# A change to a kernel

A Trainium2 kernel in raw Bass. Each change is traced through the code before it is run; then its result is given, and at the end why.

## The inputs

From the reference program:

~~~python
kernel_name = 'mk_decoder_postln_d1_seqx_r8_e80d7c'
~~~

The reference program's inputs, by name, type and shape:

~~~text
x: float32 [8, 256, 128]
ctx_1024: float32 [8, 256, 128]
L0_attn_ln_scale: float32 [128]
L0_attn_ln_bias: float32 [128]
L0_attn_qkv_kernel: float32 [128, 3, 1024]
L0_attn_out_kernel: float32 [1024, 128]
L0_xattn_Wq: float32 [128, 128]
L0_xattn_Wk: float32 [128, 128]
L0_xattn_Wv: float32 [128, 128]
L0_xattn_gru_wih: float32 [384, 128]
L0_xattn_gru_whh: float32 [384, 128]
L0_xattn_gru_bih: float32 [384]
L0_xattn_gru_bhh: float32 [384]
L0_xattn_slot_norm_w: float32 [128]
L0_xattn_input_norm_w: float32 [128]
L0_ffn_w_g: float32 [128, 8]
L0_ffn_c_fc: float32 [8, 128, 512]
L0_ffn_c_proj: float32 [8, 512, 128]
~~~

## The kernel

This version passes the check below. Parts that the changes do not touch are left out, as marked.

~~~python
from contextlib import ExitStack
import concourse.bass as bass
from concourse import mybir
F32 = mybir.dt.float32
BF16 = mybir.dt.bfloat16
I32 = mybir.dt.int32
U32 = mybir.dt.uint32
ALU = mybir.AluOpType
ACT = mybir.ActivationFunctionType
AX = mybir.AxisListType
P = 128
B8 = 8
S, B, D = 8, 256, 128
N = S * B
T = N // P
H, DH = 16, 64
HP = H // 2
SG = 4
GL = T // SG
# ... lines 20 to 22 left out
CAP = int(TOPK * 1.25 * N / E)
CAP += CAP % 2
CT = CAP // P
# ... lines 26 to 30 left out
LN_EPS, RMS_EPS, SUM_EPS, OUT_EPS = 1e-6, 1e-6, 1e-6, 1e-5
def build(nc, x, ctx_in, ln_scale, ln_bias, qkv_w, out_w, Wq, Wk, Wv, wih, whh, bih, bhh,
          slot_w, input_w, w_g, c_fc, c_proj, out):
    with ExitStack() as ctx:
        def sb(name, shape, dt=F32):
            return ctx.enter_context(nc.sbuf_tensor(name, shape, dt))
        def sem(name):
            return ctx.enter_context(nc.semaphore(name))
        ps = ctx.enter_context(nc.psum_tensor("ps", [P, 8, 512], F32))
        xg = sb("xg", [P, T, D])
        ctx_t = sb("ctx_t", [P, T, D])
        wqkv = sb("wqkv", [P, 3 * H * DH])
        wo = sb("wo", [P, HP, D])
        x1T = sb("x1T", [P, N])
        x1n = sb("x1n", [P, T, D])
# ... lines 46 to 48 left out
        ident = sb("ident", [P, P])
# ... lines 50 to 52 left out
        before = sb("before", [P, P], BF16)
        zeros = sb("zeros", [P, 8 * D])
        lnv = sb("lnv", [P, 8])
        st = sb("st", [P, T, 6])
        mv = sb("mv", [P, T, 2])
        var = sb("var", [P, T])
        rs = sb("rs", [P, T])
        rt = sb("rt", [P, T])
        xn = sb("xn", [P, GL, D])
        lnT = sb("lnT", [P, GL * P])
        pool_a = sb("pool_a", [P, HP * 512])
        pool_k = sb("pool_k", [P, HP * GL * 2 * P])
# ... lines 65 to 67 left out
        kz = pool_k[:, :].rearrange("p (h g z n) -> p h g z n", h=HP, g=GL, z=2)
# ... lines 69 to 75 left out
        ctxT = sb("ctxT", [P, HP, P])
        w_nat = sb("w_nat", [P, 9, D])
        w_kq = sb("w_kq", [P, D])
        w_v = sb("w_v", [P, D])
# ... lines 80 to 87 stand in the diff
        cfc = sb("cfc", [P, 2, F])
        cpr = sb("cpr", [P, 2, FC, D])
        c_st = sb("c_st", [P, T, 6])
        c_mv = sb("c_mv", [P, T, 2])
# ... lines 92 to 98 stand in the diff
            at[0] += n
            assert at[0] <= pool.shape[1], at[0]
            return pool[:, at[0] - n:at[0]]
        e_m = carve(pool_k, 1024).rearrange("p (r m k) -> p r m k", r=2, m=2)
        vr = carve(pool_k, 4 * (D + 1)).rearrange("p (r m d) -> p r m d", r=2, m=2)
        upd = carve(pool_k, 512).rearrange("p (r t d) -> p r t d", r=2, t=2)
        updT = carve(pool_k, 512).rearrange("p (r n) -> p r n", r=2)
        trz = carve(pool_k, 1024).rearrange("p (r t d) -> p r t d", r=2, t=2)
        new = carve(pool_k, 512).rearrange("p (r t d) -> p r t d", r=2, t=2)
        sn = carve(pool_k, 512).rearrange("p (r t d) -> p r t d", r=2, t=2)
        tmp = carve(pool_k, 256).rearrange("p (t d) -> p t d", t=2)
        tmp2 = carve(pool_k, 256).rearrange("p (t d) -> p t d", t=2)
        sq_out = carve(pool_k, 256)
        n_mx = sb("n_mx", [P, 2, 2])
        den = sb("den", [P, 2, 2])
        r_sum = sb("r_sum", [P, 2])
        x2 = pool_v[:, 0:T * D].rearrange("p (t c) -> p t c", t=T)
        hot_lo = pool_p[:, :].rearrange("p (q l) -> p q l", l=P)
        hot_hi = pool_a[:, :].rearrange("p (q l) -> p q l", l=P)
        at[0] = 0
        xe = carve(pool_k, 2 * CAP).rearrange("p (r j c) -> p r j c", r=2, j=CT)
        xeT = carve(pool_k, 2 * CAP).rearrange("p (r n) -> p r n", r=2)
        hT = carve(pool_k, 2 * FC * CAP).rearrange("p (r f n) -> p r f n", r=2, f=FC)
        eo = pool_a[:, 0:2 * CAP].rearrange("p (r j d) -> p r j d", r=2, j=CT)
        tile_hot = pool_v[:, T * D:T * D + TOPK * T * NT].rearrange("p (q l) -> p q l", l=NT)
        part = [xg, ctx_t]
        row_i = sb("row_i", [P, TOPK * T], I32)
# ... lines 126 to 155 left out
        slot = sb("slot", [P, TOPK * T])
        keep = sb("keep", [P, TOPK * T])
        slot_i = sb("slot_i", [P, TOPK * T], I32)
# ... lines 159 to 164 stand in the diff
        xn_ready = sem("xn_ready")
        b0_full, b0_free = sem("b0_full"), sem("b0_free")
        b1_full, b1_free_dve, b1_free_act = sem("b1_full"), sem("b1_free_dve"), sem("b1_free_act")
        o_full, o_free = sem("o_full"), sem("o_free")
        s_full0, s_full1, s_free0, s_free1 = sem("s_full0"), sem("s_full1"), sem("s_free0"), sem("s_free1")
        shifted, exped, probs, spread = sem("shifted"), sem("exped"), sem("probs"), sem("spread")
        pv0, pv1, ctx0, ctx1 = sem("pv0"), sem("pv1"), sem("ctx0"), sem("ctx1")
        ld_small, ld_bias, ld_in = sem("ld_small"), sem("ld_bias"), sem("ld_in")
        turned_w, w_done_dve, w_done_act = sem("turned_w"), sem("w_done_dve"), sem("w_done_act")
        c_scaled, c_rs = sem("c_scaled"), sem("c_rs")
        cT_full, cT_free, kq_full, kq_free, v_full, v_free = (sem(n) for n in ("cT_full", "cT_free", "kq_full", "kq_free", "v_full", "v_free"))
        x1_ready, x1T_full, x1T_free, h0_full, h0_free, x1n_ready = (sem(n) for n in (
            "x1_ready", "x1T_full", "x1T_free", "h0_full", "h0_free", "x1n_ready"))
        (sn_ready, t12_full, snh_ready, sB_full, negmax, exB, vr_ready, u_full, upd_ready, t3_full, updT_ready,
         g_full, rz_ready, npre_ready, new_ready, h_ready) = (sem(n) for n in (
             "sn_ready", "t12_full", "snh_ready", "sB_full", "negmax", "exB", "vr_ready", "u_full", "upd_ready",
             "t3_full", "updT_ready", "g_full", "rz_ready", "npre_ready", "new_ready", "h_ready"))
        r_zeroed, x2_stored, padded, row_done, wt_done, table_full, dst_ready, src_ready = (sem(n) for n in (
            "r_zeroed", "x2_stored", "padded", "row_done", "wt_done", "table_full", "dst_ready", "src_ready"))
        lo_ready, hi_ready, idx_ready = sem("lo_ready"), sem("hi_ready"), sem("idx_ready")
        x2_ready, x2T_full, x2T_free, lg_full = (sem(n) for n in ("x2_ready", "x2T_full", "x2T_free", "lg_full"))
        hot_ready, rank_full, top_ready, expt_ready = (sem(n) for n in (
            "hot_ready", "rank_full", "top_ready", "expt_ready"))
        ld_xe0, ld_xe1, ld_we0, ld_we1 = (sem(n) for n in ("ld_xe0", "ld_xe1", "ld_we0", "ld_we1"))
        ld_xe, ld_we = [ld_xe0, ld_xe1], [ld_we0, ld_we1]
        xeT_full, xeT_free, fc_full, gelu_done, pr_full, eo_ready, returned0, returned1 = (sem(n) for n in (
            "xeT_full", "xeT_free", "fc_full", "gelu_done", "pr_full", "eo_ready", "returned0", "returned1"))
        returned = [returned0, returned1]
        ld_part = [sem(f"ld_part{q}") for q in range(4)]
        y_ready = sem("y_ready")
        stored = sem("stored")
# ... lines 196 to 198 left out
        def b0_item(sg, k):
            return B0_ITEMS * sg + k
        def b1_item(sg, k):
            return B1_ITEMS * sg + k
# ... lines 203 to 208 stand in the diff
            def load_tokens(g0, g1, loaded):
                for g in range(g0, g1):
                    sp.dma_start(xg[:, g, :], x[:, g * 16:(g + 1) * 16, :].rearrange("s l c -> l s c")
# ... lines 212 to 216 left out
            sp.dma_start(ctx_t[:, :, :], ctx_in.rearrange("s (t p) c -> p (s t) c", p=P)).then_inc(ld_ctx, 16)
            for k, w in enumerate((Wq, Wk, Wv)):
                sp.dma_start(w_nat[:, k, :], w).then_inc(ld_small, 16)
            sp.dma_start(w_nat[:, 3:6, :], wih.rearrange("(g p) c -> p g c", p=P)).then_inc(ld_small, 16)
            sp.dma_start(w_nat[:, 6:9, :], whh.rearrange("(g p) c -> p g c", p=P)).then_inc(ld_small, 16)
            for k in range(3):
                sp.dma_start(b_rows[k:k + 1, 0, :], bih.rearrange("(a n) -> a n", a=1)).then_inc(ld_bias, 16)
                sp.dma_start(b_rows[k:k + 1, 1, :], bhh.rearrange("(a n) -> a n", a=1)).then_inc(ld_bias, 16)
            sp.dma_start(wg[:, :], w_g).then_inc(ld_bias, 16)
# ... lines 226 to 236 left out
            for half in range(2):
                sp.wait_ge(x2_ready, 2 * half + 2)
                sp.dma_start(x2_rows[half * N // 2:(half + 1) * N // 2, :].rearrange("(t p) c -> p t c", p=P),
                             x2[:, half * T // 2:(half + 1) * T // 2, :]).then_inc(x2_stored, 16)
# ... lines 241 to 255 left out
        def _(pool):
            pool.memset(ident[:, :], 0.0).then_inc(consts, 1)
            pool.memset(full_mask[:, :], 0.0).then_inc(consts, 1)
            pool.wait_ge(consts, 2)
            pool.affine_select(out=ident[:, :], in_=ident[:, :], compare_op=ALU.not_equal, fill=1.0,
                               base=0, pattern=[[-1, P]], channel_multiplier=1).then_inc(consts, 1)
            pool.affine_select(out=full_mask[:, :], in_=full_mask[:, :], compare_op=ALU.is_ge, fill=OFF,
                               base=0, pattern=[[-1, P]], channel_multiplier=1).then_inc(consts, 1)
            pool.wait_ge(consts, 4)
            cols = full_mask[:, :].rearrange("p (a s) -> p a s", s=S)
            pool.affine_select(out=cols, in_=cols, compare_op=ALU.is_ge, fill=OFF,
                               base=S - 1, pattern=[[S, P // S], [0, S]], channel_multiplier=-1).then_inc(consts, 1)
# ... lines 268 to 270 left out
            pool.memset(ones_b[:, :], 1.0).then_inc(consts, 1)
            pool.memset(before[:, :], 1.0).then_inc(consts, 1)
            pool.memset(bias[:, :], 0.0).then_inc(consts, 1)
            pool.memset(seg[:, :, :], 1.0).then_inc(consts, 1)
            pool.wait_ge(consts, 9)
            pool.affine_select(out=before[:, :], in_=before[:, :], compare_op=ALU.is_gt, fill=0.0,
                               base=0, pattern=[[1, P]], channel_multiplier=-1).then_inc(consts, 1)
            pool.memset(seg[:, :, 0:1], 0.0).then_inc(consts, 1)
# ... lines 279 to 291 stand in the diff
            pool.tensor_tensor(hot_hi[:, :, 0:NT], tile_hot, row_f[:, :].unsqueeze(2).to_broadcast([P, TOPK * T, NT]),
                               ALU.mult).then_inc(row_done, 1)
            def fetch(e, r):
                if e >= 2:
                    pool.wait_ge(xeT_full, e - 1)
                for j in range(CT):
                    c = e * CT + j
                    pool.indirect_dma_start(xe[:, r, j, :], None, x2_rows[:, :],
                                            bass.IndirectOffsetOnAxis(t_src[:, c:c + 1], 0),
                                            bounds_check=N - 1, oob_is_err=False).then_inc(ld_xe[r], 16)
# ... lines 302 to 312 left out
            pool.wait_ge(r_zeroed, 16 * TOPK * N // (P * 8))
# ... lines 314 to 319 left out
        def _(pe):
            def turn_tokens(sg):
                pe.wait_ge(xn_ready, sg + 1)
                wait(pe, b0_free, b0_item(sg, 0))
# ... lines 324 to 326 left out
            def project(sg):
                for hp in range(HP):
                    pe.wait_ge(b0_free, b0_item(sg, 1 + hp))
                    pe.matmul(ps[:, 0, :], wqkv[:, hp * P:(hp + 1) * P], lnT[:, :], start=True, stop=True
                              ).then_inc(b0_full, 1)
                    wait(pe, b1_free_dve, b1_item(sg, hp))
                    wait(pe, b1_free_act, HP * sg + hp)
                    pe.matmul(ps[:, 1, :], wqkv[:, (HP + hp) * P:(HP + hp + 1) * P], lnT[:, :],
                              start=True, stop=True).then_inc(b1_full, 1)
            def values(sg):
                for g in range(GL):
                    pe.wait_ge(b0_free, b0_item(sg, 1 + HP + g))
                    pe.matmul(ps[:, 0, :], lnT[:, g * P:(g + 1) * P], wqkv[:, 2 * H * DH:2 * H * DH + 512],
                              start=True, stop=True).then_inc(b0_full, 1)
                    pe.wait_ge(b1_free_dve, b1_item(sg, HP + g))
# ... lines 342 to 345 left out
            def scores(sg, first, g):
                n = GL * sg + g
                if g == 0:
                    pe.wait_ge(b0_free, b0_item(sg, 1 + HP))
                    pe.wait_ge(b1_free_dve, b1_item(sg, HP))
                    pe.wait_ge(b1_free_act, HP * sg + HP)
                for half in range(2):
                    if not (first and g == 0):
                        pe.wait_ge(s_free1 if half else s_free0, n)
                    for k in range(4):
                        hp = 4 * half + k
# ... lines 357 to 359 left out
                    last.then_inc(s_full1 if half else s_full0, 1)
            def weigh(sg, g, first):
                n = GL * sg + g
                pe.wait_ge(spread, n + 1)
                pe.wait_ge(b0_free, b0_item(sg, 2 + HP + g))
                pe.wait_ge(b1_free_dve, b1_item(sg, HP + 1 + g))
                for half in range(2):
                    if not (first and g == 0):
                        pe.wait_ge(ctx1 if half else ctx0, n)
                        if half == 1:
                            pe.wait_ge(o_free, n)
                    for hd in range(8 * half, 8 * half + 8):
                        lo = (hd % 2) * DH
                        last = pe.matmul(ps[lo:lo + DH, 6 + half, (hd // 2 % 4) * P:(hd // 2 % 4 + 1) * P],
                                         v[:, g, hd * DH:(hd + 1) * DH], pbd[:, g % 2, hd, :],
                                         start=True, stop=True)
                    last.then_inc(pv1 if half else pv0, 1)
            def output(n):
                pe.wait_ge(ld_wo, 16)
                pe.wait_ge(ctx0, n + 1)
                pe.wait_ge(ctx1, n + 1)
                for hp in range(HP):
                    last = pe.matmul(ps[:, 7, 0:P], ctxT[:, hp, :], wo[:, hp, :], start=(hp == 0), stop=(hp == HP - 1))
                last.then_inc(o_full, 1)
            def supergroup(sg, first, final):
                project(sg)
                if not first:
                    weigh(sg - 1, 2, False)
                scores(sg, first, 0)
                if not first:
                    output(GL * sg - 2)
                    weigh(sg - 1, 3, False)
                scores(sg, first, 1)
                if not first:
                    output(GL * sg - 1)
# ... lines 395 to 406 stand in the diff
            pe.wait_ge(zeroed, 4)
            supergroup(0, True, False)
# ... lines 409 to 458 stand in the diff
                wait(pe, snh_ready, n)
                for t in range(2):
                    pe.transpose(ps[:, 0, t * P:(t + 1) * P], sn[:, b % 2, t, :], ident[:, :])
                for t in range(2):
                    last = pe.transpose(ps[:, 0, (2 + t) * P:(3 + t) * P], h[:, 2 * b + t, :], ident[:, :])
# ... lines 464 to 486 left out
            def gates(n, b):
                pe.wait_ge(updT_ready, n + 1)
                wait(pe, npre_ready, n - 1)
                for t in range(2):
                    bank = ps[:, 4 + 2 * (b % 2) + t, :]
                    pe.matmul(bank, ones_b[:, :], bias[:, :], start=True, stop=False)
                    pe.matmul(bank[:, 0:3 * D], updT[:, b % 2, t * P:(t + 1) * P], w_ih[:, :], start=False, stop=False)
                    last = pe.matmul(bank[:, D:4 * D], snh[:, b % 4, 256 + t * P:256 + (t + 1) * P], w_hh[:, :],
                                     start=False, stop=True)
                last.then_inc(g_full, 1)
            def step(n, k):
# ... lines 498 to 501 left out
                if 0 <= k + 2 < BLOCKS:
                    score_slots(n + 2, (k + 2) % 8)
                if 0 <= k + 1 < BLOCKS:
# ... lines 505 to 513 stand in the diff
                for k in range(3, 11):
                    step(8 * it + k, k)
            for k in range(8 * (ITERS - 1) + 3, BLOCKS):
                step(k, k)
            for q in range(4):
                pe.wait_ge(x2_ready, q + 1)
                for k in range(4):
                    last = pe.transpose(ps[:, q, k * P:(k + 1) * P], x2[:, 4 * q + k, :], ident[:, :])
# ... lines 522 to 542 left out
            def turn_expert(pair, r, e):
                pe.wait_ge(ld_xe[r], 16 * CT * pair + 16 * CT)
                wait(pe, xeT_free, e)
                for j in range(CT):
                    bank, col = divmod(j * P, 512)
# ... lines 548 to 559 left out
            def reduce_expert(e, r):
                pe.wait_ge(gelu_done, FC * e + FC)
                wait(pe, eo_ready, e)
                for j in range(CT):
                    bank, col = divmod(j * P, 512)
# ... lines 565 to 581 left out
        def _(dve):
            links = [0]
            def link(ins, base=None):
# ... lines 585 to 594 stand in the diff
            def stats(g0, g1, src, eps):
                if src is not None:
                    for g in range(g0, g1):
                        last = dve.bn_stats(st[:, g, :], src[:, g, :])
                    link(last)
                for g in range(g0, g1):
                    last = dve.bn_aggr(mv[:, g, :], st[:, g, :])
                link(last)
                link(dve.tensor_scalar(var[:, g0:g1], mv[:, g0:g1, 1], eps, None, ALU.add))
                rsqrt(None, var[:, g0:g1], rs[:, g0:g1], rt[:, g0:g1])
            def normalise_in(sg):
                wait(dve, b0_full, b0_item(sg - 1, 1))
# ... lines 607 to 612 left out
            def key_low(sg, hp):
                dve.wait_ge(b1_full, b1_item(sg, hp) + 1)
                dve.tensor_copy(kz[0:DH, hp, :, 0, :], ps[0:DH, 1, :].rearrange("p (g n) -> p g n", g=GL)
                                ).then_inc(b1_free_dve, 1)
            def value_high(sg, g):
                dve.wait_ge(b1_full, b1_item(sg, HP + g) + 1)
                dve.tensor_copy(v[:, g, 512:1024], ps[:, 1, :]).then_inc(b1_free_dve, 1)
            def diagonal(n, g, base):
                dve.wait_ge(s_full0, n + 1)
                src = ps[:, 2:4, :].rearrange("p b (h k) -> p (b h) k", h=4)
# ... lines 623 to 626 left out
                last.then_inc(s_free0, 1)
            def mask_high(n, g, base):
                dve.wait_ge(s_free1, n + 1)
                hi = sc[:, g % 2, 8:16, :]
                link(dve.tensor_tensor(hi, hi, mask[:, :].unsqueeze(1).to_broadcast([P, 8, QB]), ALU.add), base)
            def shift(n, g, base):
                link(dve.tensor_reduce(mx[:, :], sc[:, g % 2, :, :], AX.X, ALU.max), base)
                dve.tensor_tensor(sc[:, g % 2, :, :], sc[:, g % 2, :, :],
                                  mx[:, :].unsqueeze(2).to_broadcast([P, H, QB]), ALU.subtract).then_inc(shifted, 1)
            def divide(n, g, base):
# ... lines 637 to 639 left out
                link(dve.tensor_tensor(pc[:, g % 2, :, :], pc[:, g % 2, :, :],
                                       sm[:, :].unsqueeze(2).to_broadcast([P, H, QB]), ALU.mult), base)
# ... lines 642 to 648 left out
                dve.tensor_copy(ctxT[:, 4:8, :], ps[:, 7, :].rearrange("p (h n) -> p h n", h=4)).then_inc(ctx1, 1)
            def residual(n):
                dve.wait_ge(o_full, n + 1)
                row = xg[:, n, :]
# ... lines 653 to 658 stand in the diff
                    if first and hp < 6:
                        if hp == 0:
                            dve.wait_ge(ld_x_rest, 16 * (T - GL))
                        for g in (GL + 2 * hp, GL + 2 * hp + 1):
                            dve.bn_stats(st[:, g, :], xg[:, g, :])
                    if not first:
                        if hp == 0:
                            residual(GL * sg - 3)
                        if hp == 2:
# ... lines 668 to 673 stand in the diff
                    context_high(GL * sg - 2)
                diagonal(GL * sg, 0, base)
                mask_high(GL * sg, 0, base)
                if not first:
                    residual(GL * sg - 2)
                shift(GL * sg, 0, base)
                divide(GL * sg, 0, base)
                turn_blocks(GL * sg, 0, not first)
                if not first:
# ... lines 683 to 686 left out
                if not first:
                    residual(GL * sg - 1)
# ... lines 689 to 691 left out
                turn_blocks(GL * sg + 1, 1, not first)
                if not final:
                    normalise_in(sg + 1)
# ... lines 695 to 708 stand in the diff
                shift(GL * sg + 3, 3, base)
            dve.memset(kz[DH:P, :, :, 0, :], 0.0).then_inc(zeroed, 1)
            dve.wait_ge(ld_x, 16 * GL)
            stats(0, GL, xg, LN_EPS)
            normalise_in(0)
            dve.wait_ge(consts, 5)
# ... lines 715 to 721 left out
            with dve.Fori(1, SG - 1) as sg:
                supergroup(sg, False, False, sg * PER - PER)
                assert links[0] - done == PER, links[0] - done
            links[0] = done + PER * (SG - 2)
            supergroup(SG - 1, False, True, None)
            residual(T - 3)
            divide(T - 1, 3, None)
# ... lines 729 to 781 stand in the diff
            def normalise_slots(n, b):
                wait(dve, t12_full, n - 1)
                dve.tensor_tensor(sn[:, b % 2, :, :], h[:, 2 * b:2 * b + 2, :],
                                  r_h[:, 2 * b:2 * b + 2].unsqueeze(2).to_broadcast([P, 2, D]), ALU.mult
# ... lines 786 to 791 left out
            def scale_values(n, b, base):
# ... lines 793 to 795 left out
                dve.tensor_tensor(vr[:, b % 2, :, 0:D], vp[:, 2 * b:2 * b + 2, :],
                                  vr[:, b % 2, :, D:D + 1].to_broadcast([P, 2, D]), ALU.mult).then_inc(vr_ready, 1)
            def scale_updates(n, b, base):
# ... lines 799 to 803 left out
                dve.tensor_tensor(upd[:, b % 2, :, :], u[:, :, 0:D], r_sum[:, :].unsqueeze(2).to_broadcast([P, 2, D]),
                                  ALU.mult).then_inc(upd_ready, 1)
            def candidate(n, b, base):
                dve.wait_ge(rz_ready, n + 1)
                g = ps[:, 4 + 2 * (b % 2):6 + 2 * (b % 2), :]
                link(dve.scalar_tensor_tensor(tmp, trz[:, b % 2, :, 0:D], 1.0, g[:, :, 3 * D:4 * D], ALU.add, ALU.mult), base)
                dve.scalar_tensor_tensor(new[:, b % 2, :, :], tmp, 0.5, g[:, :, 0:D], ALU.mult, ALU.add
                                         ).then_inc(npre_ready, 1)
            def blend(n, b, base, final):
                dve.wait_ge(new_ready, n + 1)
                hb = h[:, 2 * b:2 * b + 2, :]
                nb = new[:, b % 2, :, :]
                link(dve.tensor_tensor(tmp2, hb, nb, ALU.subtract), base)
                link(dve.scalar_tensor_tensor(tmp2, trz[:, b % 2, :, D:2 * D], 1.0, tmp2, ALU.add, ALU.mult), base)
# ... lines 818 to 829 stand in the diff
                        b = (k - 1) % 8
                        slot_scale(2 * (b - 3), 2 * b + 2, base)
                if 0 <= k + 1 < BLOCKS:
                    scale_updates(n + 1, (k + 1) % 8, base)
                if 0 <= k + 2 < BLOCKS:
# ... lines 835 to 843 stand in the diff
            done = links[0]
            PER_IT = 8 * (2 + 2 + 1 + 1 + 1) + 2 * 12
            with dve.Fori(0, ITERS - 1) as it:
# ... lines 847 to 914 left out
            for k in range(TOPK):
                half = slice(k * T, (k + 1) * T)
# ... lines 917 to 925 left out
            dve.scalar_tensor_tensor(t_dst[:, :], t_row[:, :], -1.0, t_tmp2[:, :], ALU.add, ALU.add).then_inc(dst_ready, 1)
            def take_batch(e, r):
                dve.wait_ge(xeT_full, e + 1)
                src = ps[:, 0:2, :].rearrange("p b n -> p (b n)")[:, 0:CAP]
                dve.tensor_copy(xeT[:, r, :], src).then_inc(xeT_free, 1)
            def weigh_output(pair, e, r, reuse):
# ... lines 932 to 934 left out
                src = ps[:, 6:8, :].rearrange("p b n -> p (b n)")[:, 0:CAP].rearrange("p (j d) -> p j d", j=CT)
# ... lines 936 to 949 left out
            for q in range(4):
                g0, g1 = 4 * q, 4 * q + 4
# ... lines 952 to 961 left out
        def _(act):
            def turned(sg):
                act.wait_ge(b0_full, b0_item(sg, 0) + 1)
                act.activation(lnT[:, :], ps[:, 0, :], ACT.Identity, bias=lnv[:, 1:2], scale=lnv[:, 0:1]
                               ).then_inc(b0_free, 1)
            def query(sg, hp):
                act.wait_ge(b0_full, b0_item(sg, 1 + hp) + 1)
                act.activation(qT[:, hp, :], ps[:, 0, :], ACT.Copy).then_inc(b0_free, 1)
            def key_high(sg, hp):
                act.wait_ge(b1_full, b1_item(sg, hp) + 1)
                act.activation(kz[DH:P, hp, :, 1, :], ps[DH:P, 1, :].rearrange("p (g n) -> p g n", g=GL), ACT.Copy
                               ).then_inc(b1_free_act, 1)
            def value_low(sg, g):
                act.wait_ge(b0_full, b0_item(sg, 1 + HP + g) + 1)
                act.activation(v[:, g, 0:512], ps[:, 0, :], ACT.Copy).then_inc(b0_free, 1)
            def diagonal(n, g, reuse):
# ... lines 978 to 980 left out
                src = ps[:, 4:6, :].rearrange("p b (h k) -> p (b h) k", h=4)
# ... lines 982 to 984 left out
                last.then_inc(s_free1, 1)
# ... lines 986 to 1000 left out
            def context_low(n):
                act.wait_ge(pv0, n + 1)
                act.activation(ctxT[:, 0:4, :], ps[:, 6, :].rearrange("p (h n) -> p h n", h=4), ACT.Copy
                               ).then_inc(ctx0, 1)
            def supergroup(sg, first, final):
# ... lines 1006 to 1020 left out
                diagonal(GL * sg + 1, 1, not first)
                value_low(sg, 0)
                value_low(sg, 1)
                exponent(GL * sg + 1, 1, not first)
                value_low(sg, 2)
                value_low(sg, 3)
                context_low(GL * sg)
                expand(GL * sg + 1, 1, not first)
                diagonal(GL * sg + 2, 2, True)
                if not final:
                    turned(sg + 1)
# ... lines 1032 to 1037 stand in the diff
            act.dma_start(lnv[:, 0:1], ln_scale.rearrange("(p a) -> p a", a=1)).then_inc(ld_vec, 16)
            act.dma_start(lnv[:, 1:2], ln_bias.rearrange("(p a) -> p a", a=1)).then_inc(ld_vec, 16)
            act.wait_ge(ld_in, 32)
            act.activation(lnv[:, 4:5], lnv[:, 2:3], ACT.Copy, scale=float(D) ** -0.5).then_inc(w_done_act, 1)
            act.wait_ge(ld_vec, 32)
            turned(0)
            act.wait_ge(zeroed, 4)
            supergroup(0, True, False)
# ... lines 1046 to 1074 stand in the diff
            def exponents(n, b):
                act.wait_ge(negmax, n + 1)
                wait(act, u_full, n - 1)
                wait(act, vr_ready, n - 1)
                for m in range(2):
                    last = act.activation(e_m[:, b % 2, m, :], ps[:, 1, m * 256:(m + 1) * 256], ACT.Exp,
                                          bias=n_mx[:, b % 2, m:m + 1], accum_out=den[:, b % 2, m:m + 1])
                last.then_inc(exB, 1)
            def keep_updates(n, b):
                act.wait_ge(t3_full, n + 1)
                act.activation(updT[:, b % 2, :], ps[:, 3, 0:256], ACT.Copy).then_inc(updT_ready, 1)
# ... lines 1086 to 1111 left out
            for q in range(4):
                act.wait_ge(x2T_full, q + 1)
                act.activation(x1T[:, 512 * q:512 * q + 512], ps[:, q, :], ACT.Copy).then_inc(x2T_free, 1)
            act.wait_ge(top_ready, 1)
            act.activation(expt[:, :, :], top[:, :, :], ACT.Exp).then_inc(expt_ready, 1)
            def gelu(pair, r, e):
                for f in range(FC):
# ... lines 1119 to 1121 left out
                    src = ps[:, b0:b0 + 2, :].rearrange("p b n -> p (b n)")[:, 0:CAP]
                    act.activation(hT[:, r, f, :], src, ACT.Gelu).then_inc(gelu_done, 1)
# ... lines 1124 to 1147 left out
~~~

## The check

Each version is built for the chip and then run in the instruction-level simulator with its race detector on. The run must end, and the outputs must be finite and agree with the reference within bounds. A version can fail by a data race, a semaphore race, a deadlock, NaN or inf, wrong values, a read of memory that it has not written, or a refusal by the build. The simulator fills memory that was never written with NaN and refuses most reads of bytes that still belong to an earlier tile.

## Change 1, to the kernel above

~~~diff
--- before.py
+++ after.py
@@ -80,8 +80,11 @@
         w_ih = sb("w_ih", [P, 3 * D])
         w_hh = sb("w_hh", [P, 3 * D])
         b_rows = sb("b_rows", [3, 2, 3 * D])
+        b_one = b_rows[:, :, :].rearrange("p a n -> p (a n)")[:, 0:4 * D]
         b_sum = sb("b_sum", [3, 4 * D])
         b_part = sb("b_part", [3, 4 * D])
+        c_var = sb("c_var", [P, T])
+        c_rt = sb("c_rt", [P, T])
         b_cut = sb("b_cut", [3, 4 * D], BF16)
         bias = sb("bias", [P, 4 * D], BF16)
         wg = sb("wg", [P, E])
@@ -92,7 +95,7 @@
         c_r = sb("c_r", [P, T])
         sq = sb("sq", [P, T])
         r_h = sb("r_h", [P, T])
-        cT = pool_a[:, 0:N]
+        cT = x1T[:, :]
         snh = pool_a[:, N:N + 4 * 512].rearrange("p (r n) -> p r n", r=4)
         at = [0]
         def carve(pool, n):
@@ -159,6 +162,8 @@
         x2_rows = nc.dram_tensor("x2_rows", [N, D], F32, kind="Internal").ap()
         results = nc.dram_tensor("results", [TOPK * N, D], F32, kind="Internal").ap()
         ld_x, ld_x_rest, ld_ctx, ld_w, ld_wo, ld_vec = (sem(n) for n in ("ld_x", "ld_x_rest", "ld_ctx", "ld_w", "ld_wo", "ld_vec"))
+        pool_link = sem("pool_link")
+        biases = sem("biases")
         consts = sem("consts")
         zeroed = sem("zeroed")
         dve_link = sem("dve_link")
@@ -203,6 +208,8 @@
         def wait(eng, s, value):
             if not (isinstance(value, int) and value <= 0):
                 eng.wait_ge(s, value)
+        def quarter(tiles, j):
+            return tiles[:, 8 * (j % 2) + j // 2:8 * (j % 2) + j // 2 + 7:2, :]
         BLOCKS = ITERS * B8
         @block.sync
         def _(sp):
@@ -279,13 +286,30 @@
             pool.iota(iota_i[:, :], pattern=[[1, E]], base=0, channel_multiplier=0).then_inc(consts, 1)
             pool.iota(row_i[:, :], pattern=[[P, TOPK * T]], base=1, channel_multiplier=1).then_inc(consts, 1)
             pool.iota(iota_pi[:, :], pattern=[[1, P]], base=0, channel_multiplier=0).then_inc(consts, 1)
+            def link(count, ins):
+                ins.then_inc(pool_link, 1)
+                pool.wait_ge(pool_link, count)
+            pool.wait_ge(ld_bias, 112)
+            pool.tensor_copy(b_sum[:, 0:D], b_rows[:, 0, 2 * D:3 * D]).then_inc(pool_link, 1)
+            pool.tensor_tensor(b_sum[:, D:3 * D], b_rows[:, 0, 0:2 * D], b_rows[:, 1, 0:2 * D], ALU.add).then_inc(pool_link, 1)
+            link(3, pool.tensor_copy(b_sum[:, 3 * D:4 * D], b_rows[:, 1, 2 * D:3 * D]))
+            link(4, pool.tensor_copy(b_cut[:, :], b_sum[:, :]))
+            pool.wait_ge(consts, 14)
+            link(5, pool.tensor_scalar(b_part[:, :], b_cut[:, :], ident[0:3, 0:1], None, ALU.mult))
+            for k in (1, 2):
+                link(4 * k + 2, pool.tensor_tensor(b_sum[:, :], b_sum[:, :], b_cut[:, :], ALU.subtract))
+                link(4 * k + 3, pool.tensor_copy(b_cut[:, :], b_sum[:, :]))
+                link(4 * k + 4, pool.tensor_scalar(b_one[:, :], b_cut[:, :], ident[0:3, k:k + 1], None, ALU.mult))
+                link(4 * k + 5, pool.tensor_tensor(b_part[:, :], b_part[:, :], b_one[:, :], ALU.add))
+            pool.tensor_copy(bias[0:3, :], b_part[:, :]).then_inc(biases, 1)
             pool.wait_ge(c_rs, 1)
             for g in range(4):
                 rows4 = ctx_t[:, 4 * g:4 * g + 4, :]
                 pool.tensor_tensor(rows4, rows4, c_r[:, 4 * g:4 * g + 4].unsqueeze(2).to_broadcast([P, 4, D]), ALU.mult
                                    ).then_inc(c_scaled, 1)
-            pool.wait_ge(h0_free, 4)
-            pool.tensor_copy(x1n[:, :, :], h[:, :, :]).then_inc(x1n_ready, 1)
+            for j in range(4):
+                pool.wait_ge(h0_free, j + 1)
+                pool.tensor_copy(quarter(x1n, j), quarter(h, j)).then_inc(x1n_ready, 1)
             pool.wait_ge(h_ready, BLOCKS)
             pool.memset(hot_hi[:, :, 2 * NT:P], 0.0).then_inc(padded, 1)
             pool.wait_ge(hi_ready, 1)
@@ -395,12 +419,44 @@
                 values(sg)
                 weigh(sg, 0, first)
                 scores(sg, first, 2)
-                if not final:
+                if final:
+                    turn_weights()
+                else:
                     turn_tokens(sg + 1)
                 output(GL * sg)
                 weigh(sg, 1, first)
                 scores(sg, first, 3)
                 output(GL * sg + 1)
+            def turn_weights():
+                pe.wait_ge(ld_small, 16 * 5)
+                pe.wait_ge(b0_free, b0_item(SG, 0))
+                pe.matmul(ps[:, 0, 0:P], w_nat[:, 1, :], w_nat[:, 0, :], start=True, stop=True)
+                for k in range(2, 5):
+                    last = pe.transpose(ps[:, 0, (k - 1) * P:k * P], w_nat[:, k, :], ident[:, :])
+                last.then_inc(turned_w, 1)
+                pe.wait_ge(b1_free_dve, b1_item(SG, 0))
+                for k in range(5, 9):
+                    last = pe.transpose(ps[:, 1, (k - 5) * P:(k - 4) * P], w_nat[:, k, :], ident[:, :])
+                last.then_inc(turned_w, 1)
+            def turn_context(q):
+                pe.wait_ge(c_scaled, q + 1)
+                if q < 2:
+                    pe.wait_ge(w_done_dve, 2)
+                    pe.wait_ge(w_done_act, 3)
+                else:
+                    pe.wait_ge(cT_free, q - 1)
+                for k in range(4):
+                    last = pe.transpose(ps[:, q % 2, k * P:(k + 1) * P], ctx_t[:, 4 * q + k, :], ident[:, :])
+                last.then_inc(cT_full, 1)
+            def turn_x1(q):
+                pe.wait_ge(x1_ready, q + 1)
+                if q < 2:
+                    pe.wait_ge(cT_free, q + 3)
+                else:
+                    pe.wait_ge(x1T_free, q - 1)
+                for k in range(4):
+                    last = pe.transpose(ps[:, q % 2, k * P:(k + 1) * P], xg[:, 4 * q + k, :], ident[:, :])
+                last.then_inc(x1T_full, 1)
             pe.wait_ge(consts, 5)
             turn_tokens(0)
             pe.wait_ge(ld_w, 16)
@@ -409,50 +465,41 @@
             with pe.Fori(1, SG - 1) as sg:
                 supergroup(sg, False, False)
             supergroup(SG - 1, False, True)
+            turn_context(0)
+            turn_context(1)
             weigh(SG - 1, 2, False)
+            turn_context(2)
+            turn_context(3)
             output(T - 2)
-            weigh(SG - 1, 3, False)
-            output(T - 1)
-            pe.wait_ge(ld_small, 16 * 5)
-            pe.wait_ge(s_free0, T)
-            pe.wait_ge(s_free1, T)
-            pe.matmul(ps[:, 2, 0:P], w_nat[:, 1, :], w_nat[:, 0, :], start=True, stop=True)
-            for k in range(2, 5):
-                pe.transpose(ps[:, 2, (k - 1) * P:k * P], w_nat[:, k, :], ident[:, :])
-            for k in range(5, 9):
-                last = pe.transpose(ps[:, 3, (k - 5) * P:(k - 4) * P], w_nat[:, k, :], ident[:, :])
-            last.then_inc(turned_w, 1)
-            pe.wait_ge(w_done_dve, 4)
             for q in range(4):
-                pe.wait_ge(c_scaled, q + 1)
-                for k in range(4):
-                    last = pe.transpose(ps[:, 2 + q, k * P:(k + 1) * P], ctx_t[:, 4 * q + k, :], ident[:, :])
-                last.then_inc(cT_full, 1)
-            for q in range(4):
+                pe.wait_ge(s_free1 if q >= 2 else s_free0, T)
+                pe.wait_ge(w_done_dve, 2)
                 pe.wait_ge(cT_free, q + 1)
                 pe.matmul(ps[:, 2 + q, :], w_kq[:, :], cT[:, 512 * q:512 * q + 512], start=True, stop=True
                           ).then_inc(kq_full, 1)
+            weigh(SG - 1, 3, False)
+            turn_x1(0)
+            turn_x1(1)
             for q in range(4):
                 pe.wait_ge(kq_free, q + 1)
                 for k in range(4):
                     last = pe.matmul(ps[:, 2 + q, k * P:(k + 1) * P], cT[:, (4 * q + k) * P:(4 * q + k + 1) * P],
                                      w_v[:, :], start=True, stop=True)
                 last.then_inc(v_full, 1)
-            for q in range(4):
-                pe.wait_ge(x1_ready, q + 1)
-                if q > 1:
-                    pe.wait_ge(v_free, q - 1)
-                bank = (0, 1, 2, 3)[q]
+                if q == 1:
+                    output(T - 1)
+            turn_x1(2)
+            for j in range(4):
+                if j == 2:
+                    turn_x1(3)
+                pe.wait_ge(x1T_free, 2 + 2 * (j // 2))
+                if j < 2:
+                    pe.wait_ge(v_free, j + 3)
+                else:
+                    pe.wait_ge(o_free, T)
                 for k in range(4):
-                    last = pe.transpose(ps[:, bank, k * P:(k + 1) * P], xg[:, 4 * q + k, :], ident[:, :])
-                last.then_inc(x1T_full, 1)
-            pe.wait_ge(x1T_free, 4)
-            for q in range(4):
-                if q < 2:
-                    pe.wait_ge(v_free, q + 3)
-                for k in range(4):
-                    last = pe.transpose(ps[:, 4 + q, k * P:(k + 1) * P], x1T[:, (4 * q + k) * P:(4 * q + k + 1) * P],
-                                        ident[:, :])
+                    t = 2 * (4 * (j % 2) + k) + j // 2
+                    last = pe.transpose(ps[:, 4 + j, k * P:(k + 1) * P], x1T[:, t * P:(t + 1) * P], ident[:, :])
                 last.then_inc(h0_full, 1)
             def turn_slots(n, b):
                 pe.wait_ge(sn_ready, n + 1)
@@ -505,9 +552,8 @@
                     update_slots(n + 1, (k + 1) % 8)
                 if 0 <= k < BLOCKS:
                     gates(n, k % 8)
-            pe.wait_ge(consts, 14)
+            pe.wait_ge(biases, 1)
             pe.wait_ge(h0_free, 4)
-            pe.wait_ge(x1n_ready, 1)
             for k in range(-3, 3):
                 step(k, k)
             with pe.Fori(0, ITERS - 1) as it:
@@ -585,10 +631,12 @@
                 links[0] += 1
                 ins.then_inc(dve_link, 1)
                 dve.wait_ge(dve_link, links[0] if base is None else base + links[0])
-            def rsqrt(base, a, y, t):
-                link(dve.tensor_scalar(t.bitcast(I32), a.bitcast(I32), 1, None, ALU.logical_shift_right), base)
-                link(dve.tensor_scalar(y.bitcast(I32), t.bitcast(I32), -1.0, float(0x5F3759DF), ALU.mult, ALU.add), base)
-                for _ in range(3):
+            def rsqrt(base, a, y, t, guess=True, steps=3):
+                if guess:
+                    link(dve.tensor_scalar(t.bitcast(I32), a.bitcast(I32), 1, None, ALU.logical_shift_right), base)
+                    link(dve.tensor_scalar(y.bitcast(I32), t.bitcast(I32), -1.0, float(0x5F3759DF), ALU.mult, ALU.add),
+                         base)
+                for _ in range(steps):
                     link(dve.tensor_tensor(t, y, y, ALU.mult), base)
                     link(dve.scalar_tensor_tensor(t, t, -0.5, a, ALU.mult, ALU.mult), base)
                     link(dve.scalar_tensor_tensor(y, t, 1.5, y, ALU.add, ALU.mult), base)
@@ -653,6 +701,18 @@
                 dve.tensor_tensor(row, row, ps[:, 7, 0:P], ALU.add).then_inc(o_free, 1)
                 dve.wait_ge(o_free, n + 1)
                 dve.bn_stats(st[:, n, :], row)
+            def context_scale(part):
+                if part < 2:
+                    for g in range(part * T // 2, (part + 1) * T // 2):
+                        last = dve.bn_aggr(c_mv[:, g, :], c_st[:, g, :])
+                    link(last)
+                elif part == 2:
+                    link(dve.tensor_tensor(c_var[:, :], c_mv[:, :, 0], c_mv[:, :, 0], ALU.mult))
+                    link(dve.scalar_tensor_tensor(c_var[:, :], c_var[:, :], RMS_EPS, c_mv[:, :, 1], ALU.add, ALU.add))
+                    rsqrt(None, c_var[:, :], c_r[:, :], c_rt[:, :], True, 1)
+                else:
+                    rsqrt(None, c_var[:, :], c_r[:, :], c_rt[:, :], False, 2)
+                    dve.tensor_copy(c_rt[:, :], c_r[:, :]).then_inc(c_rs, 1)
             def supergroup(sg, first, final, base):
                 for hp in range(HP):
                     key_low(sg, hp)
@@ -668,6 +728,8 @@
                             divide(GL * sg - 1, 3, base)
                         if hp == 3:
                             turn_blocks(GL * sg - 1, 3, True)
+                    if final and hp >= 4:
+                        context_scale(hp - 4)
                 if first:
                     stats(GL, T, None, LN_EPS)
                 else:
@@ -695,14 +757,23 @@
                 context_high(GL * sg)
                 if first:
                     dve.wait_ge(ld_ctx, 16)
-                for g in range(GL):
-                    dve.bn_stats(c_st[:, GL * sg + g, :], ctx_t[:, GL * sg + g, :])
+                if not final:
+                    for g in range(GL):
+                        dve.bn_stats(c_st[:, GL * sg + g, :], ctx_t[:, GL * sg + g, :])
                 diagonal(GL * sg + 2, 2, base)
                 mask_high(GL * sg + 2, 2, base)
                 residual(GL * sg)
                 shift(GL * sg + 2, 2, base)
                 divide(GL * sg + 2, 2, base)
                 turn_blocks(GL * sg + 2, 2, True)
+                if first:
+                    for g in range(T - GL, T):
+                        dve.bn_stats(c_st[:, g, :], ctx_t[:, g, :])
+                if final:
+                    dve.wait_ge(ld_in, 32)
+                    dve.wait_ge(turned_w, 1)
+                    dve.tensor_scalar(w_kq[:, :], ps[:, 0, 0:P], lnv[:, 3:4], None, ALU.mult).then_inc(w_done_dve, 1)
+                    dve.tensor_scalar(w_v[:, :], ps[:, 0, P:2 * P], lnv[:, 3:4], None, ALU.mult).then_inc(w_done_dve, 1)
                 context_high(GL * sg + 1)
                 diagonal(GL * sg + 3, 3, base)
                 mask_high(GL * sg + 3, 3, base)
@@ -729,53 +800,25 @@
             turn_blocks(T - 1, 3, True)
             context_high(T - 2)
             residual(T - 2)
+            def first_norm(g0, g1):
+                stats(g0, g1, None, OUT_EPS)
+                for g in range(g0, g1):
+                    last = dve.tensor_scalar(xg[:, g, :], xg[:, g, :], mv[:, g, 0:1], rs[:, g:g + 1],
+                                             ALU.subtract, ALU.mult)
+                    if g % 4 == 3:
+                        last.then_inc(x1_ready, 1)
+            first_norm(0, T - GL)
             context_high(T - 1)
-            residual(T - 1)
-            dve.wait_ge(ld_in, 32)
-            dve.wait_ge(turned_w, 1)
-            for dst, src, sc1 in ((w_kq[:, :], ps[:, 2, 0:P], lnv[:, 3:4]), (w_v[:, :], ps[:, 2, P:2 * P], lnv[:, 3:4])):
-                dve.tensor_scalar(dst, src, sc1, None, ALU.mult).then_inc(w_done_dve, 1)
-            dve.tensor_copy(w_ih[:, D:3 * D], ps[:, 2, 2 * P:4 * P])
-            dve.tensor_copy(w_ih[:, 0:D], ps[:, 3, 0:P]).then_inc(w_done_dve, 1)
-            dve.tensor_copy(w_hh[:, :], ps[:, 3, P:4 * P]).then_inc(w_done_dve, 1)
-            for g in range(T):
-                last = dve.bn_aggr(c_mv[:, g, :], c_st[:, g, :])
-            link(last)
-            link(dve.tensor_tensor(var[:, :], c_mv[:, :, 0], c_mv[:, :, 0], ALU.mult))
-            link(dve.scalar_tensor_tensor(var[:, :], var[:, :], RMS_EPS, c_mv[:, :, 1], ALU.add, ALU.add))
-            rsqrt(None, var[:, :], c_r[:, :], rt[:, :])
-            dve.tensor_copy(rt[:, :], c_r[:, :]).then_inc(c_rs, 1)
-            for g in range(T):
-                last = dve.bn_aggr(mv[:, g, :], st[:, g, :])
-            link(last)
-            link(dve.tensor_scalar(var[:, :], mv[:, :, 1], OUT_EPS, None, ALU.add))
-            rsqrt(None, var[:, :], rs[:, :], rt[:, :])
-            for g in range(T):
-                last = dve.tensor_scalar(xg[:, g, :], xg[:, g, :], mv[:, g, 0:1], rs[:, g:g + 1], ALU.subtract, ALU.mult)
-                if g % 4 == 3:
-                    last.then_inc(x1_ready, 1)
             for q in range(4):
                 dve.wait_ge(v_full, q + 1)
                 dve.tensor_copy(vp[:, 4 * q:4 * q + 4, :], ps[:, 2 + q, :].rearrange("p (t d) -> p t d", t=4)
                                 ).then_inc(v_free, 1)
-            dve.wait_ge(ld_bias, 112)
-            dve.tensor_copy(b_sum[:, 0:D], b_rows[:, 0, 2 * D:3 * D])
-            dve.tensor_tensor(b_sum[:, D:3 * D], b_rows[:, 0, 0:2 * D], b_rows[:, 1, 0:2 * D], ALU.add)
-            link(dve.tensor_copy(b_sum[:, 3 * D:4 * D], b_rows[:, 1, 2 * D:3 * D]))
-            dve.wait_ge(consts, 14)
-            link(dve.tensor_copy(b_cut[:, :], b_sum[:, :]))
-            link(dve.tensor_scalar(b_part[:, :], b_cut[:, :], ident[0:3, 0:1], None, ALU.mult))
-            for k in (1, 2):
-                link(dve.tensor_tensor(b_sum[:, :], b_sum[:, :], b_cut[:, :], ALU.subtract))
-                link(dve.tensor_copy(b_cut[:, :], b_sum[:, :]))
-                link(dve.scalar_tensor_tensor(b_part[:, :], b_cut[:, :], ident[0:3, k:k + 1], b_part[:, :],
-                                              ALU.mult, ALU.add))
-            link(dve.tensor_copy(bias[0:3, :], b_part[:, :]))
-            def squares(b):
-                for t in (2 * b, 2 * b + 1):
-                    last = dve.tensor_tensor_reduce(sq_out[:, t % 2 * D:t % 2 * D + D], h[:, t, :], h[:, t, :], 1.0, 0.0, ALU.mult, ALU.add,
-                                                    sq[:, t:t + 1])
-                return last
+                if q == 2:
+                    residual(T - 1)
+                    first_norm(T - GL, T)
+            def squares(t):
+                return dve.tensor_tensor_reduce(sq_out[:, t % 2 * D:t % 2 * D + D], h[:, t, :], h[:, t, :], 1.0, 0.0,
+                                                ALU.mult, ALU.add, sq[:, t:t + 1])
             def slot_scale(t0, t1, base):
                 link(dve.tensor_scalar(var[:, t0:t1], sq[:, t0:t1], 1.0 / D, RMS_EPS, ALU.mult, ALU.add), base)
                 rsqrt(base, var[:, t0:t1], r_h[:, t0:t1], rt[:, t0:t1])
@@ -818,12 +861,15 @@
                 dve.scalar_tensor_tensor(hb, tmp2, 0.5, nb, ALU.mult, ALU.add).then_inc(h_ready, 1)
                 if not final:
                     dve.wait_ge(h_ready, n + 1)
-                    link(squares(b), base)
+                    squares(2 * b)
+                    link(squares(2 * b + 1), base)
             def step(n, k, base):
                 if 0 <= k - 1:
                     candidate(n - 1, (k - 1) % 8, base)
                 if 0 <= k + 2 < BLOCKS:
                     maxima(n + 2, (k + 2) % 8)
+                if k == 1:
+                    dve.wait_ge(x1n_ready, 4)
                 if 0 <= k - 1:
                     blend(n - 1, (k - 1) % 8, base, k - 1 >= BLOCKS - 8)
                     if (k - 1) % 4 == 3 and k - 1 < BLOCKS - 8:
@@ -835,9 +881,11 @@
                     scale_values(n + 2, (k + 2) % 8, base)
                 if 0 <= k + 4 < BLOCKS:
                     normalise_slots(n + 4, (k + 4) % 8)
-            dve.wait_ge(h0_free, 4)
-            for b in range(B8):
-                link(squares(b))
+            for half in range(2):
+                dve.wait_ge(h0_free, 2 * half + 2)
+                for t in range(half, T, 2):
+                    last = squares(t)
+            link(last)
             slot_scale(0, T, None)
             for k in range(-4, 3):
                 step(k, k, None)
@@ -1032,6 +1080,11 @@
                 exponent(GL * sg + 2, 2, True)
                 context_low(GL * sg + 1)
                 expand(GL * sg + 2, 2, True)
+                if final:
+                    act.wait_ge(turned_w, 2)
+                    act.activation(w_ih[:, D:3 * D], ps[:, 0, 2 * P:4 * P], ACT.Copy)
+                    act.activation(w_ih[:, 0:D], ps[:, 1, 0:P], ACT.Copy).then_inc(w_done_act, 1)
+                    act.activation(w_hh[:, :], ps[:, 1, P:4 * P], ACT.Copy).then_inc(w_done_act, 1)
                 diagonal(GL * sg + 3, 3, True)
             act.dma_start(lnv[:, 2:3], slot_w.rearrange("(p a) -> p a", a=1)).then_inc(ld_in, 16)
             act.dma_start(lnv[:, 3:4], input_w.rearrange("(p a) -> p a", a=1)).then_inc(ld_in, 16)
@@ -1046,29 +1099,35 @@
             with act.Fori(1, SG - 1) as sg:
                 supergroup(sg, False, False)
             supergroup(SG - 1, False, True)
+            def keep_context(q):
+                act.wait_ge(cT_full, q + 1)
+                act.activation(cT[:, 512 * q:512 * q + 512], ps[:, q % 2, :], ACT.Copy).then_inc(cT_free, 1)
             exponent(T - 1, 3, True)
+            keep_context(0)
+            keep_context(1)
+            context_low(T - 2)
             expand(T - 1, 3, True)
-            context_low(T - 2)
-            context_low(T - 1)
-            for q in range(4):
-                act.wait_ge(cT_full, q + 1)
-                act.activation(cT[:, 512 * q:512 * q + 512], ps[:, 2 + q, :], ACT.Copy).then_inc(cT_free, 1)
+            keep_context(2)
+            keep_context(3)
             act.wait_ge(w_done_act, 1)
             for q in range(4):
                 act.wait_ge(kq_full, q + 1)
                 act.activation(kq[:, 512 * q:512 * q + 512], ps[:, 2 + q, :], ACT.Copy, scale=lnv[:, 4:5]
                                ).then_inc(kq_free, 1)
+            context_low(T - 1)
+            act.wait_ge(v_full, 4)
             for q in range(4):
                 act.wait_ge(x1T_full, q + 1)
                 for g in range(4):
                     base = (4 * q + g) * 16
                     last = act.activation(x1T[:, :].rearrange("p (s b) -> p s b", s=S)[:, :, base:base + 16],
-                                          ps[:, q, g * P:(g + 1) * P].rearrange("p (l s) -> p s l", s=S), ACT.Copy)
+                                          ps[:, q % 2, g * P:(g + 1) * P].rearrange("p (l s) -> p s l", s=S), ACT.Copy)
                 last.then_inc(x1T_free, 1)
-            for q in range(4):
-                act.wait_ge(h0_full, q + 1)
-                act.activation(h[:, 4 * q:4 * q + 4, :], ps[:, 4 + q, :].rearrange("p (t d) -> p t d", t=4), ACT.Copy
-                               ).then_inc(h0_free, 1)
+                if q % 2 == 1:
+                    for j in (q - 1, q):
+                        act.wait_ge(h0_full, j + 1)
+                        act.activation(quarter(h, j), ps[:, 4 + j, :].rearrange("p (t d) -> p t d", t=4), ACT.Copy
+                                       ).then_inc(h0_free, 1)
             def keep_turned(n, b):
                 act.wait_ge(t12_full, n + 1)
                 act.activation(snh[:, b % 4, :], ps[:, 0, :], ACT.Copy).then_inc(snh_ready, 1)
~~~

### Trace

**Step 1. Inventory in diff order.**
- Buffers: `b_one` is a view of `b_rows`; `c_var` and `c_rt` are [P,16]; `cT` moves from `pool_a` to `x1T`.
- Semaphores `pool_link` and `biases`; helper `quarter`.
- Pool: bias sums; `x1n` copied in four quarters.
- PE: `turn_weights` (banks 0, 1), `turn_context` and `turn_x1` (banks 0/1), kq before the last `weigh`, h transposes in banks 4..7.
- PE waits on `biases` instead of `consts` and `x1n_ready`.
- DVE: split `rsqrt`, `context_scale`, earlier `c_st` statistics, w_kq/w_v scaling in the final supergroup, `first_norm` in two parts, `squares(t)`, `x1n_ready` wait at k == 1.
- Act: w_ih and w_hh copies, `keep_context`, interleaved x1T and h copies.

**Step 2. Pool bias chain.** Does the count hold? Two plain increments plus `link(3, ...)` make 3, then 4 and 5. For k=1 the counts are 6, 7, 8, 9, and for k=2 they are 10, 11, 12, 13. Each wait needs every earlier increment. `b_one` overwrites `b_rows` only at count 8, after the reads finished at count 3. `ld_bias` reaches 7 × 16 = 112. The `bias` memset counted into `consts` is covered by `pool.wait_ge(consts, 14)`. PE's `biases` wait then covers `bias`.

**Step 3. Context statistics.** `c_st` rows 0..3 and 12..15 are written in supergroup 0, rows 4..7 in 1, and rows 8..11 in 2. Row 11 is followed by the link in `mask_high` before the final supergroup's `bn_aggr`. The `context_scale` calls sit at hp 4..7 of the final supergroup only, so the PER assertion sees no new link. One `rsqrt` step plus two makes three, and `c_var` survives between the parts. The `c_rs` copy follows a link on `c_r`, so Pool's scaling reads finished values.

**Step 4. Banks 0 and 1 for the weights.** `b0_item(SG, 0)` is 4 × 13 = 52 and `b1_item(SG, 0)` is 4 × 12 = 48, which cover all bank readers counted there. DVE reads bank 0 columns 0:2P after `turned_w` 1; Act reads columns 2P:4P after `turned_w` 2. Does anything order these two reads? No wait names the other engine's completion. The Trainium skill's PSUM page says that even two readers on the same bank and quadrant collide. Act must first pass `expand(14)` and `context_low(13)`, so overlap is unlikely in time, and whether the detector pairs two reads is not shown. This remains a possible conflict. `turn_context(0)` waits for `w_done_dve` 2 and `w_done_act` 3 (one initial, two new), so the later overwrite is guarded.

**Step 5. Tail order, looking for a cycle.** PE runs contexts 0, 1, `weigh(3,2)`, contexts 2, 3, `output(14)`, kq, `weigh(3,3)`, x1 0 and 1, then v.
- `weigh(3,2)` needs `o_free` 14; DVE's `residual(13)` gives it, fed by `output(13)`, already issued.
- Act's `expand(15)` needs DVE's `turn_blocks(15)`, which comes before `context_high(14)`; there is no circle.
- `weigh(3,3)` needs `o_free` 15 from `residual(14)`, which precedes `first_norm(0, 12)`.
- `output(15)` is issued after v's q=1; DVE asks for `o_full` 16 after copying q=2, which PE reaches without waiting on that residual.
- `turn_x1(3)` waits for `x1_ready` 4, given by the second `first_norm`.
The printed waits contain no cycle.

**Step 6. x1T reuse and quarters.** Act waits for `v_full` 4 before overwriting cT, so all PE reads of cT are complete. After q=0 and 1, columns s*256..s*256+127 are complete, which are the even tiles. For j=0, t is 0, 2, 4, 6; for j=1, 8, 10, 12, 14; j=2 and 3 take the odd tiles. `quarter` names the same tiles: for j=3, 9:16:2. Bank 4 waits for `v_free` 3 and bank 5 for 4. Banks 6 and 7 have `o_free` 16, after `output(15)` waited for both ctx semaphores. Where `kq` and `vp` lie is in left-out lines and is not judged.

**Step 7. The moved first norm.** Are the `st` rows finished when `bn_aggr` reads them? `residual(n)` ends:
`dve.wait_ge(o_free, n + 1)`
`dve.bn_stats(st[:, n, :], row)`
The statistic carries no increment. For `first_norm(0, 12)`, row 11 was written in the final supergroup, and later links in shift and divide order it before the aggregate.

The second call differs. At q == 2 the DVE stream is `residual(T - 1)`, then `first_norm(T - GL, T)`. That calls `stats(12, 16, None, OUT_EPS)`; with `src` None, `link(last)` after the statistics is skipped. The next instructions are `bn_aggr` for g = 12, 13, 14, 15. The last reads `st[:, 15, :]`, written four instructions earlier, with no DVE wait in between.

**Step 8. Could another line close it?** The `o_free` wait covers only the tensor_tensor before the `bn_stats`. `link(last)` waits after all four aggregates, too late. The removed code put linked context operations between `residual(T - 1)` and these aggregates, so its waits covered row 15. In `stats(GL, T, None)` of supergroup 0, the hp 6 and 7 key handshakes through PE provide the order; no such handshake exists here. The Trainium skill's VectorE page says that the drain does not make a same-engine read-after-write safe without a semaphore. An intervening operation may hide the stale value in time, but no semaphore orders the pair.

**Step 9. Remaining places.** Startup `squares(t)` with stride 2 writes the same `sq_out` half for eight consecutive instructions without a link, a write-write concern; `sq` itself is linked through the last instruction. The wait for `x1n_ready` 4 at k == 1 precedes the first blend that rewrites h. The new SBUF growth is 128 bytes per partition.

**Step 10. Weighing.** The unordered write and read of `st[:, 15, :]` exists on every schedule. The bank 0 reads are a possible second conflict, earlier in the program but less certain to be reported. Both belong to the same class. A data race is forecast, most likely the one on `st`, rather than a hang or wrong values.

Verdict before the run: it fails with a data race (chance of passing: 14 in 100).

### Result

The version failed with a data race.

~~~text
PsumBankConflict: PSUM bank conflict (core 0): Activation READ(ps) and the earlier DVE READ(ps) both use PSUM bank 0, partitions 0-31, and nothing orders them: the earlier instruction is DVE instruction #377 and engine Activation is only synchronized with DVE instructions through #375.
Prior Instruction I-3055 : DVE TensorScalarPtr out=[dt.float32@w_v_set:[[128, 128], [1, 128]]] in=[dt.float32@ps_set+128:[[4096, 128], [1, 128]], dt.float32@lnv_set+3:[[8, 128], [1, 1]]] op0=AluOpType.mult reverse0=False op1=AluOpType.bypass reverse1=False apply_transpose=False is_tensor_scalar_addr=False is_scalar_tensor_tensor=False is_tensor_tensor_scan=False negate_second_output=False  update:S[w_done_dve]++1
Current Instruction I-4744 : ACT Activation wait:S[turned_w]>=2 out=[dt.float32@w_ih_set+128:[[384, 128], [1, 256]]] in=[dt.float32@ps_set+256:[[4096, 128], [1, 256]], 0, 1, 0] func=ActivationFunctionType.Copy 
~~~

## Trying a fix

Step 4 found it: Activation's `w_ih` read of bank 0 (I-4744) waits only for `turned_w`, so DVE #377, the `w_v` scaling (I-3055), stays unordered. Act needs `w_done_dve` 2. The unlinked pairs of Steps 7 (`st` row 15) and 9 (`sq_out`) are mended too.

~~~diff
--- before.py
+++ after.py
@@ -701,5 +701,5 @@
                 dve.tensor_tensor(row, row, ps[:, 7, 0:P], ALU.add).then_inc(o_free, 1)
                 dve.wait_ge(o_free, n + 1)
-                dve.bn_stats(st[:, n, :], row)
+                return dve.bn_stats(st[:, n, :], row)
             def context_scale(part):
                 if part < 2:
@@ -815,5 +815,5 @@
                                 ).then_inc(v_free, 1)
                 if q == 2:
-                    residual(T - 1)
+                    link(residual(T - 1))
                     first_norm(T - GL, T)
             def squares(t):
@@ -885,6 +885,5 @@
                 dve.wait_ge(h0_free, 2 * half + 2)
                 for t in range(half, T, 2):
-                    last = squares(t)
-            link(last)
+                    link(squares(t))
             slot_scale(0, T, None)
             for k in range(-4, 3):
@@ -1083,4 +1082,5 @@
                 if final:
                     act.wait_ge(turned_w, 2)
+                    act.wait_ge(w_done_dve, 2)
                     act.activation(w_ih[:, D:3 * D], ps[:, 0, 2 * P:4 * P], ACT.Copy)
                     act.activation(w_ih[:, 0:D], ps[:, 1, 0:P], ACT.Copy).then_inc(w_done_act, 1)
~~~

`w_done_dve` reaches 2 only when both scalings are complete, and DVE needs nothing from Act's later lines to get there, so no cycle appears. The new links lie outside both counted loops, before `done = links[0]` is taken again, so the loop counts hold. The remaining risk is a fault hidden behind the first. Chance of passing: 75 in 100.

The patched version passed the check.

The run confirms that the patched version passes on the simulator; it was not run on a chip. The `w_done_dve` wait cures the bank 0 conflict, because Act's read now follows both DVE scalings. It also holds Act's two bank 1 copies behind the scalings, an order that the bank rule does not ask for. No run tested the `st` link or the `sq_out` links alone, so neither need is proven.

## Why change 1 failed

The Trainium skill's PSUM page gives the rule that decides: ScalarE and VectorE must not read one bank and quadrant together, disjoint columns included. There the overlap was measured as `PSUM_COLLISION` with wrong data, so on a chip these reads, where they coincide, can raise that error and leave wrong values in the copied weights. Before the change DVE alone copied the turned weights out of PSUM.

The trace in hindsight. The outcome was right, but the pair ranked first was the wrong one. Step 4 found the true pair, yet called overlap "unlikely in time", which no wait ensures: DVE's scalings directly follow `turn_blocks(14)`, and Act's copies directly follow `expand(14)`. Step 10 then chose "most likely the one on `st`".

The first result settles step 4's doubt: the checker pairs two reads. The `st[:, 15, :]` pair of steps 7 and 8 and the `sq_out` overlap of step 9 never came to a report; the patched version orders both, so its pass does not show whether the checker would have refused either.

Steps 4 and 5 leaned on left-out lines for the 13 and 12 items, and `expand`.

To carry over. When a change lets two of TensorE, ScalarE and VectorE access one PSUM bank in the same 32-partition quadrant, check that semaphores order the two accesses, even for two reads or disjoint columns; a shared wait on the TensorE producer does not order two readers.
